# A change to a kernel

A Trainium2 kernel in raw Bass. Each change is traced through the code before it is run; then its result is given, and at the end why.

## The inputs

From the reference program:

~~~python
kernel_name = 'mk_conv_seq_d4_conv_nchw16_r4_045031'
~~~

The reference program's inputs, by name, type and shape:

~~~text
x: float32 [16, 16, 32, 32]
L0_conv_pn_g: float32 [1024]
L0_conv_pn_b: float32 [1024]
L0_conv_Wqk_p: float32 [1024, 2048]
L0_conv_Wv_p: float32 [1024, 1024]
L0_conv_conv_p_w: float32 [128, 1, 3, 3]
L0_conv_conv_p_b: float32 [128]
L0_conv_Wout_p: float32 [1024, 1024]
L0_conv_pln_g: float32 [1024]
L0_conv_pln_b: float32 [1024]
L0_conv_Wqk_w: float32 [1024, 2048]
L0_conv_wn_g: float32 [16384]
L0_conv_wn_b: float32 [16384]
L0_conv_Wv_w: float32 [16384, 1024]
L0_conv_conv_w_w: float32 [128, 1, 3, 3]
L0_conv_conv_w_b: float32 [128]
L0_conv_Wout_w: float32 [1024, 16384]
L1_conv_w1: float32 [16, 16, 3, 3]
L1_conv_b1: float32 [16]
L1_conv_w2: float32 [16, 16, 3, 3]
L1_conv_b2: float32 [16]
L2_conv_w1: float32 [16, 16, 3, 3]
L2_conv_b1: float32 [16]
L2_conv_w2: float32 [16, 16, 3, 3]
L2_conv_b2: float32 [16]
L3_conv_alpha_param: float32 []
L3_conv_beta_param: float32 []
~~~

## The kernel

This version passes the check below. Parts that the changes do not touch are left out, as marked.

~~~python
from contextlib import ExitStack
import concourse.bass as bass
from concourse import mybir
F32 = mybir.dt.float32
FR = mybir.dt.float32r
ALU = mybir.AluOpType
ACT = mybir.ActivationFunctionType
AX = mybir.AxisListType
P = 128
B, C, S = 16, 16, 32
HEADS = 8
PS = 8
PPW = S // PS
TOK = B * PPW * PPW
PD = PS * PS * C
WD = S * S * C
DH = PD // HEADS
KC = PD // P
TT = TOK // P
NBLK = TT * HEADS
BL = B // TT
G = 4
RG = S // G
WP = S + 2
ROWF = WP * B
ROW = S * B
NSLOT = 4
SLOTF = KC * 1024
HALFF = SLOTF // 2
PREFIX = ["q", "V0", "V1", "V2", "V3", "V4", "k", "V5", "V6", "V7", "v", "wq", "V8", "V9", "wk", "V10", "o",
          "V11", "V12", "V13", "V14", "V15"]
NV = WD // P // KC
NO = WD // 1024
STEPS = 10
NCH = 4
CC = C // NCH
HALF = ROW // 2
SLOTS = STEPS * NCH
LOOP_FROM = NCH + 3
LOOPS = (SLOTS + 1 - LOOP_FROM) // NCH
LOOP_END = LOOP_FROM + NCH * LOOPS
LN_EPS, D_EPS, DT = 1e-5, 1e-6, 0.01
LN2 = 0.6931471805599453
NCONV = 4
WB = 8
EDGES = (0, 8, 16, 24, 28, 32)
SLOTS_OF = (4, 8, 12, 14, 16)
WAVES = len(SLOTS_OF)
NPIECE = 4
QUAD = 32
def columns(w, layer):
    return (0 if w == 0 else EDGES[w] - 1 - layer), (S if w == WAVES - 1 else EDGES[w + 1] - 1 - layer)
CONV_INSIDE = {4: (0, 0), 5: (0, 1), 6: (0, 2), 7: (0, 3), 8: (1, 0), 9: (1, 1), 10: (1, 2), 11: (1, 3),
               12: (2, 1), 13: (2, 3), 14: (3, 1), 15: (3, 3)}
CONV_AFTER = {11: [(2, 0)], 12: [(2, 2)], 13: [(3, 0)], 14: [(3, 2)], 15: [(4, layer) for layer in range(NCONV)]}
CONV_ORDER = [c for s_ in range(NO) for c in ([CONV_INSIDE[s_]] if s_ in CONV_INSIDE else []) + CONV_AFTER.get(s_, [])]
assert CONV_ORDER == [(w, layer) for w in range(WAVES) for layer in range(NCONV)]
def halo_rows(eng, copy, shifts, w, layer, source, waits, halo_sem):
    a_, b_ = columns(w, layer)
    src, halo = source
    at = slice(a_ * B, b_ * B)
    cols = lambda part, g0, g1, dw: src[part, g0:g1, a_ + dw:b_ + dw, :].rearrange("p g w b -> p g (w b)")
    for semaphore, count in waits:
        eng.wait_ge(semaphore, count)
    for dw in shifts:
        copy(halo[dw * QUAD:(dw + 1) * QUAD, 1:G, at], cols(slice(P - QUAD, P), 0, G - 1, dw)).then_inc(halo_sem, 1)
    for n, dw in enumerate(shifts):
        eng.wait_ge(halo_sem, (w * NCONV + layer) * 2 * len(shifts) + n + 1)
        copy(halo[dw * QUAD:dw * QUAD + C, 0:G - 1, at], cols(slice(0, C), 1, G, dw)).then_inc(halo_sem, 1)
def parts(x):
    return [(2, S)] if x < NCH - 1 else [(2, S // 2 + 1), (S // 2 + 1, S)]
def chunk_bank(x, half):
    return 4 + x if half or x < NCH - 1 else 2
def conv_done(w, layer):
    return w * NCONV // 2 + layer // 2 + 1
PARAMS = [("pn_g", KC), ("pn_b", KC), ("pln_g", KC), ("pln_b", KC), ("wn_g", P), ("wn_b", P),
          ("cp_w", 9), ("cp_b", 1), ("cw_w", KC), ("cw_b", KC), ("conv_b", NCONV), ("alpha", 1), ("beta", 1),
          ("ident", P), ("mask", P), ("pool", P)]
COL, _at = {}, 0
for _n, _w in PARAMS:
    COL[_n] = (_at, _at + _w)
    _at += _w
NPARAM = _at
UX = ((1, "SV"), (-1, "-SV"))
UY = ((0, "2DV"), (1, "DV"), (-1, "DV"))
UXY = ((2, "DS"), (1, "2DS"), (-1, "-2DS"), (-2, "-DS"))
UYY = ((0, "6DD"), (1, "4DD"), (-1, "4DD"), (2, "DD"), (-2, "DD"))
UXX = ((0, "-2SS"), (2, "SS"), (-2, "SS"))
MATS = ["SV", "-SV", "DV", "2DV", "SS", "-2SS", "DS", "2DS", "-2DS", "-DS", "DD", "4DD", "6DD"]
NF = (S - 2) * B
EDGE_BANK = (3, 4, 0, 1)
NVM = 2 * len(MATS) * P
def build(nc, x_patch, x_window, x_conv, params, wqk_p, wv_p, wout_p, wqk_w, wv_w, wout_w,
          conv_band, conv_halo, vmats, edge, out):
    with ExitStack() as ctx:
        def sb(name, cols):
            return ctx.enter_context(nc.sbuf_tensor(name, [P, cols], F32))
        def sem(name):
            return ctx.enter_context(nc.semaphore(name))
        with ExitStack() as shared:
            vmr = shared.enter_context(nc.sbuf_tensor("vmr", [P, NVM], FR))
            u_parts = shared.enter_context(nc.sbuf_tensor("u_parts", [P, 2 * NCH * ROWF], FR))
        ring = sb("ring", NSLOT * SLOTF)
        prm = sb("prm", NPARAM)
# ... lines 105 to 109 left out
        reg_c = sb("reg_c", 2048)
# ... lines 111 to 115 left out
        bank = ctx.enter_context(nc.psum_tensor("bank", [P, 8, 512], F32))
        def par(name):
            a, b = COL[name]
            return prm[:, a:b]
        ident = par("ident")
        pick = par("mask")
        slot = [ring[:, r * SLOTF:(r + 1) * SLOTF].rearrange("p (k n) -> p k n", k=KC) for r in range(NSLOT)]
        half = [ring[:, r * HALFF:(r + 1) * HALFF].rearrange("p (k n) -> p k n", k=KC) for r in range(2 * NSLOT)]
# ... lines 124 to 135 left out
        xa4 = xa[:, :].rearrange("p (g w b) -> p g w b", g=G, b=B)
        xb4 = reg_d[:, :].rearrange("p (g w b) -> p g w b", g=G, b=B)
        at = [0]
        def sm(cols):
            at[0] += cols
            return small[:, at[0] - cols:at[0]]
# ... lines 142 to 150 left out
        dt_ab, five_ab, ten_ab = (sm(2) for _ in range(3))
        neg_b, mid = (sm(1) for _ in range(2))
# ... lines 153 to 159 left out
        ve = {n: sem("ve_" + n) for n in (
            "order", "consts", "patch_centred", "fl", "pool_sums", "win_sums", "win_centred", "win_sq_sums", "xw", "pl_sums",
            "pl_sq_sums", "pln", "negmax", "prob", "pf", "dsl", "stage", "conv", "bank_turn", "img",
            "clip1", "clipxy", "clip2", "num", "slope", "outer", "cross", "kh", "diff", "clipd", "u", "scales", "fin", "halo", "u_in")}
        ac = {n: sem("ac_" + n) for n in (
            "order", "patch_sq", "patch_std", "fl", "win_sq", "win_std", "pl_std", "qkv", "vt", "exp", "pt", "rows",
            "wwk", "wv", "conv", "p2", "sqr", "sqxy", "lnw", "psq", "w15", "lnd", "inv", "end_k", "up_h", "ends", "x3", "pad", "hi", "hi_first", "halo", "u_in")}
        po = {n: sem("po_" + n) for n in ("zero", "bandz", "pick", "padz", "lo", "lo_first", "cxy", "m", "absum", "hn")}
        ld_last, st_out = [sem(f"ld_last{n}") for n in range(NPIECE)], sem("st_out")
        block = ctx.enter_context(nc.Block())
        CB = (RG + 2) * C
# ... lines 171 to 173 left out
        def halo_source(layer):
            return (xa4, halo_of[0]) if layer % 2 == 0 else (xb4, halo_of[1])
        def halo_waits(w, layer):
            if layer == 0:
                return [(ve["stage"], SLOTS_OF[w]), (po["zero"], 4)]
            before = ve if layer % 2 == 0 else ac
            return [(before["conv"], conv_done(w, layer - 1))]
        la = [NVM + 2 * NCH * ROWF]
        def arena(cols):
            la[0] += cols
            return ring[:, la[0] - cols:la[0]]
        u = [reg_a[:, x * ROWF:(x + 1) * ROWF] for x in range(3)] + [reg_g[:, 0:ROWF]]
        u3 = lambda c: u[c].rearrange("p (w b) -> p w b", b=B)
        x3 = arena(NCH * ROW).rearrange("p (x n) -> p x n", x=NCH)
        edge_m = arena(P)
        dual = lambda cols: [arena(cols) for _ in range(2)]
        u_hi = [u_parts[:, c * ROWF:(c + 1) * ROWF] for c in range(NCH)]
        u_lo = [u_parts[:, (NCH + c) * ROWF:(NCH + c + 1) * ROWF] for c in range(NCH)]
        u_in = lambda c: u[c][:, B:(S + 1) * B]
        u_half = lambda c, half: u[c][:, B + half * HALF:B + (half + 1) * HALF]
        FIRST, SECOND = slice(0, B + HALF), slice(B + HALF, ROWF)
        fld = dual(5 * NF)
        p2, cxy, mxy, slope = dual(NF), dual(NF), dual(NF), dual(NF)
        ab, abs_ = dual(2 * NF), dual(NF)
        num = dual(2 * NF)
        lnw, den = dual(NF), dual(2 * NF)
        kh = dual(2 * NF)
# ... lines 201 to 203 left out
        def bank_set(q):
            return 5 - 5 * q
        def fields_in(q, n, m=1):
            return bank[:, bank_set(q) + n:bank_set(q) + n + m, 0:NF]
        def mat(name, first):
            n = MATS.index(name) + (0 if first else len(MATS))
            return vmr[:, n * P:(n + 1) * P]
        def half_ready(eng, k, h):
            eng.wait_ge(ld_half[2 * (k % NSLOT) + h], 16 * (k // NSLOT + 1))
        k1 = len(PREFIX)
        thin_kinds = [kind for kind in PREFIX if kind[0] in "Vw"]
        U_W = 2 * (max(thin_kinds.index("wq"), thin_kinds.index("wk")) + 1)
        U_V = 2 * len(thin_kinds)
        U_ALL = U_V + 2 * NO
        def released(k, h):
            kind = PREFIX[k] if k < k1 else None
            if kind in ("q", "k", "v"):
                return pe["qkv"], 4 * ("q", "k", "v").index(kind) + 2 * (h + 1)
            if kind == "o":
                return pe["out"], 2 * (h + 1)
            return pe["slot_used"], 2 * (thin_kinds.index(kind) if kind else len(thin_kinds) + k - k1) + h + 1
# ... lines 225 to 266 left out
        def _(te):
            def all_sum(dst, src, ready, value, signal):
                te.wait_ge(ready, value)
                te.matmul(dst, ones[:, :], src, start=True, stop=True).then_inc(pe[signal], 1)
# ... lines 271 to 287 left out
            def thin(k, lhs, b_, n0, start, stop, pieces=False, inside=None):
                for c in range(KC):
                    if inside and c == (KC // NPIECE if pieces else KC // 2):
                        conv(*inside)
                    if pieces and c % (KC // NPIECE) == 0:
                        te.wait_ge(ld_last[c // (KC // NPIECE)], 16)
                    if not pieces and c % (KC // 2) == 0:
                        half_ready(te, k, c // (KC // 2))
                    for j in range(4):
                        ins = te.matmul(bank[32 * j:32 * j + 32, b_, n0:n0 + 256], lhs(c),
                                        slot[k % NSLOT][:, c, 256 * j:256 * j + 256],
                                        start=start and c == 0, stop=stop and c == KC - 1, skip_group_check=True)
                    if c % (KC // 2) == KC // 2 - 1:
                        ins.then_inc(pe["slot_used"], 1)
            def v_slot(s):
                k = PREFIX.index(f"V{s}")
                thin(k, lambda c: xw[:, (s * KC + c) * B:(s * KC + c) * B + 2 * B], 7, 0, s == 0, False)
            def keep_busy(times):
                for _ in range(times):
                    te.matmul(bank[:, 6, :], ones[:, :], prm[:, 0:512], start=True, stop=True)
# ... lines 308 to 323 left out
            def w_slot(kind):
                te.wait_ge(ve["pln"], 1)
                thin(PREFIX.index(kind), lambda c: pln[:, c * 2 * B:(c + 1) * 2 * B], 6, 256 * ("wq", "wk").index(kind), True, True)
# ... lines 327 to 397 left out
            for n in range(11, NV):
                v_slot(n)
            def conv(w, layer):
                a_, b_ = columns(w, layer)
                src, halo = halo_source(layer)
                n = (b_ - a_) * B
                out_ = lambda g0, g1: bank[:, layer % 2, g0 * n:g1 * n]
                if layer == 0:
                    te.wait_ge(ve["stage"], SLOTS_OF[w])
                    if w:
                        te.wait_ge(ac["conv"], conv_done(w - 1, NCONV - 2))
                elif layer % 2:
                    te.wait_ge(ac["conv"], conv_done(w, layer - 1))
                    if layer == 1 and w:
                        te.wait_ge(ve["conv"], conv_done(w - 1, NCONV - 1))
                else:
                    te.wait_ge(ve["conv"], conv_done(w, layer - 1))
                for dw in range(3):
                    te.matmul(out_(0, G), bands[:, layer * 3 + dw, C:C + P], src[:, :, a_ + dw:b_ + dw, :],
                              start=(dw == 0), stop=False, skip_group_check=True)
                te.wait_ge(ac["halo"], 2 * (w * NCONV + layer + 1))
                te.wait_ge(ve["halo"], 4 * (w * NCONV + layer + 1))
                te.matmul(out_(0, G - 1), hmats[0:6 * C, layer, :], halo[0:6 * C, 0:G - 1, a_ * B:b_ * B],
                          start=False, stop=True, skip_group_check=True)
                te.matmul(out_(G - 1, G), hmats[0:6 * C, layer + NCONV, :], halo[0:6 * C, G - 1, a_ * B:b_ * B],
                          start=False, stop=True, skip_group_check=True).then_inc(pe["conv"], 1)
            def chunk_rows(x, g, half):
                w0 = half * S // 2
                return te.matmul(bank[QUAD * g:QUAD * (g + 1), chunk_bank(x, half), (1 - half) * HALF:(2 - half) * HALF],
                                 pick[:, x * QUAD:(x + 1) * QUAD],
                                 xa4[:, g, 1 + w0:1 + w0 + S // 2, :], start=True, stop=True, skip_group_check=True)
            for s_ in range(NO):
                i, m = s_ // NSLOT, s_ % NSLOT
                te.wait_ge(ve["bank_turn"], s_ + 1)
                if s_ == G:
                    te.wait_ge(ld_band, 16 * (RG + 9))
                thin(k1 + s_, lambda c: wft[:, c * 2 * B:(c + 1) * 2 * B], 4 + m, 0, True, True, s_ == NO - 1, CONV_INSIDE.get(s_))
                for w, layer in CONV_AFTER.get(s_, ()):
                    conv(w, layer)
                if s_ == NO - 2:
                    te.wait_ge(po["pick"], 1)
                    te.wait_ge(ve["conv"], conv_done(2, NCONV - 1))
                    for x in range(NCH):
                        te.wait_ge(ve["bank_turn"], NO + min(x, 2) + 1)
                        for g in range(G):
                            ins = chunk_rows(x, g, 0)
                        ins.then_inc(pe["chunk"], 1)
            te.wait_ge(ac["u_in"], NCH)
            te.wait_ge(ve["bank_turn"], NO + NSLOT)
            for x in range(NCH):
                if x == 0:
                    te.wait_ge(ve["conv"], conv_done(WAVES - 1, NCONV - 1))
                for g in range(G):
                    ins = chunk_rows(x, g, 1)
                ins.then_inc(pe["chunk"], 1)
            def stencil(dst, part, first, terms, high):
                p3 = part.rearrange("p (w b) -> p w b", b=B)
                for n, (off, m) in enumerate(terms):
                    last = te.matmul(dst[:, 0:NF], mat(m, first), p3[:, 2 + off:S + off, :],
                                     start=(high and n == 0), stop=(not high and n == len(terms) - 1))
                return last
            def fields(k, c, first, reuse):
                b1 = bank_set((c + 1) % 2)
                if first and c == 0:
                    te.wait_ge(ac["u_in"], NCH + 2)
                    te.wait_ge(ve["u_in"], 2)
                te.wait_ge(ac["hi"], k)
                if reuse:
                    te.wait_ge(ve["num"], k - 2)
                stencil(bank[:, b1 + 2, :], u_hi[c], first, UXY, True)
                te.wait_ge(po["lo"], k)
                stencil(bank[:, b1 + 2, :], u_lo[c], first, UXY, False)
                if reuse:
                    te.wait_ge(ve["kh"], k - 2)
                for n, terms in enumerate((UX, UY)):
                    stencil(bank[:, b1 + n, :], u_hi[c], first, terms, True)
                    ins = stencil(bank[:, b1 + n, :], u_lo[c], first, terms, False)
                ins.then_inc(pe["fld1"], 1)
                if reuse or c:
                    te.wait_ge(ve["clip2"], k - 1)
                for n, terms in enumerate((UYY, UXX)):
                    stencil(bank[:, 3 + n, :], u_hi[c], first, terms, True)
                    ins = stencil(bank[:, 3 + n, :], u_lo[c], first, terms, False)
                ins.then_inc(pe["fld2"], 1)
            te.wait_ge(ld_vm, 16)
            te.wait_ge(ac["hi_first"], NCH)
            te.wait_ge(po["lo_first"], NCH)
            for c in range(NCH):
                fields(c + 1, c, True, c >= 2)
            with te.Fori(1, STEPS) as i:
                for c in range(NCH):
                    fields(i * NCH + (c + 1), c, False, True)
            te.wait_ge(ld_edge, 16)
# ... lines 491 to 500 left out
        def _(v):
            n_order = [0]
            def then(ins):
                n_order[0] += 1
                ins.then_inc(ve["order"], 1)
                v.wait_ge(ve["order"], n_order[0])
            def kb(row, k):
                return row.unsqueeze(1).to_broadcast([P, k, row.shape[1]])
# ... lines 509 to 628 left out
            then(v.tensor_scalar(reg_b[:, 0:64], ones[:, 0:64], ds[:, 0:1], None, ALU.mult))
            v.tensor_scalar(reg_b[:, 64:128], ones[:, 0:64], ds[:, 1:2], None, ALU.mult).then_inc(ve["dsl"], 1)
            v.wait_ge(pe["ds"], 1)
            for t in range(TT):
# ... lines 633 to 635 left out
            v.wait_ge(ld_img, 16)
            v.wait_ge(po["zero"], 1)
            for t in range(TT):
                tr = reg_b[:, 1024 * (1 - t):1024 * (2 - t)].rearrange("p (w n) -> p w n", n=32)
                then(v.transpose(tr, rows[:, t, :].rearrange("p (r w c) -> p w r c", r=2, w=S)))
                then(v.tensor_tensor(tr, tr, kb(dst[:, t * 32:(t + 1) * 32], S), ALU.mult))
                xv = xa4[:, :, 1:S + 1, t * BL:(t + 1) * BL].rearrange("p g w b -> p w g b")
                v.tensor_tensor(xv, xv, tr.rearrange("p w (g b) -> p w g b", b=BL), ALU.add).then_inc(ve["img"], 1)
            v.wait_ge(ac["wv"], 1)
            wv_s, w0, t1, t2 = (reg_b[:, 256 * n:256 * n + 256] for n in range(4))
# ... lines 646 to 653 left out
            v.wait_ge(ve["img"], TT)
            v.tensor_tensor(wft, t1, t2, ALU.add).then_inc(ve["bank_turn"], NSLOT)
            def conv(w, layer):
                a_, b_ = columns(w, layer)
                v.wait_ge(pe["conv"], w * NCONV + layer + 1)
                xv = xa4[:, :, 1 + a_:1 + b_, :]
                v.scalar_tensor_tensor(
                    xv, bank[:, layer % 2, 0:G * (b_ - a_) * B].rearrange("p (g w b) -> p g w b", g=G, b=B),
                    par("conv_b")[:, layer:layer + 1], xv, ALU.add, ALU.add).then_inc(ve["conv"], 1)
            def halo_and_conv(w, layer):
                halo_rows(v, v.tensor_copy, (1, 2), w, layer, halo_source(layer), halo_waits(w, layer), ve["halo"])
                if layer % 2:
                    conv(w, layer)
            for s_ in range(NO):
                i, m = s_ // NSLOT, s_ % NSLOT
                if s_ in CONV_INSIDE:
                    halo_and_conv(*CONV_INSIDE[s_])
                v.wait_ge(pe["slot_used"], U_V + 2 * (s_ + 1))
                tr = reg_b[:, 1024 + 256 * m:1024 + 256 * (m + 1)]
                v.transpose(tr, bank[:, 4 + m, 0:256]).then_inc(ve["bank_turn"], 1)
                v.wait_ge(ve["bank_turn"], s_ + NSLOT + 1)
                if i < G - 1:
                    xv = xa4[:, m, 1 + WB * i:1 + WB * (i + 1), :]
                    got = tr.rearrange("p (w b) -> p w b", b=2 * B)[:, :, 0:B]
                else:
                    c0 = EDGES[3 + m // 2]
                    xv = xa4[:, m % 2 * 2:m % 2 * 2 + 2, 1 + c0:1 + c0 + WB // 2, :]
                    got = tr.rearrange("p (g w b) -> p g w b", g=2, b=2 * B)[:, :, :, 0:B]
                v.tensor_tensor(xv, xv, got, ALU.add).then_inc(ve["stage"], 1)
                for w, layer in CONV_AFTER.get(s_, ()):
                    halo_and_conv(w, layer)
            def f(par_, n, m=1):
                return fld[par_][:, n * NF:(n + m) * NF]
            def slot_step(k, q, c, new, old, first=False):
                n = 1 - q
                if old:
                    v.wait_ge(po["m"], k - 1)
                    v.wait_ge(ac["sqxy"], k - 1)
                    v.tensor_tensor(num[n][:, 0:NF], mxy[n], fields_in(n, 2)[:, 0, :], ALU.subtract).then_inc(ve["num"], 1)
                if new:
                    v.wait_ge(pe["fld1"], k)
                    v.tensor_scalar(f(q, 0, 2).rearrange("p (x n) -> p x n", x=2), fields_in(q, 0, 2), 10.0, -10.0,
                                    ALU.min, ALU.max).then_inc(ve["clip1"], 1)
                    v.tensor_scalar(fields_in(q, 2)[:, 0, :], fields_in(q, 2)[:, 0, :], 10.0, -10.0,
                                    ALU.min, ALU.max).then_inc(ve["clipxy"], 1)
                    v.wait_ge(pe["fld2"], k)
                    v.tensor_scalar(f(q, 3, 2).rearrange("p (x n) -> p x n", x=2), bank[:, 3:5, 0:NF], 10.0, -10.0,
                                    ALU.min, ALU.max).then_inc(ve["clip2"], 1)
                if old:
                    v.wait_ge(ve["num"], k - 1)
                    v.wait_ge(po["hn"], k - 1)
                    v.wait_ge(ac["inv"], k - 1)
                    v.tensor_tensor(kh[n].rearrange("p (x n) -> p x n", x=2), num[n].rearrange("p (x n) -> p x n", x=2),
                                    fields_in(n, 0, 2), ALU.mult).then_inc(ve["kh"], 1)
                if new:
                    v.wait_ge(ac["sqr"], k)
                    v.scalar_tensor_tensor(slope[q], fields_in(q, 1)[:, 0, :], 1.0, p2[q],
                                           ALU.add, ALU.add).then_inc(ve["slope"], 1)
                    v.wait_ge(ve["clip2"], k)
                    v.scalar_tensor_tensor(ab[q].rearrange("p (x n) -> p x n", x=2), fields_in(q, 0, 2), 1.0,
                                           f(q, 3, 2).rearrange("p (x n) -> p x n", x=2),
                                           ALU.add, ALU.mult).then_inc(ve["outer"], 1)
                    v.wait_ge(po["cxy"], k)
                    v.wait_ge(ve["clipxy"], k)
                    v.scalar_tensor_tensor(cxy[q], cxy[q], -2.0, fields_in(q, 2)[:, 0, :],
                                           ALU.mult, ALU.mult).then_inc(ve["cross"], 1)
                if not old:
                    return
                v.wait_ge(ac["ends"], k - 1)
                v.scalar_tensor_tensor(dif, end_k[n], ten_ab[:, 0:1], end_h[n],
                                       ALU.min, ALU.add).then_inc(ve["diff"], 1)
                v.wait_ge(ve["diff"], k - 1)
                v.tensor_scalar(dif, dif, mid, DT, ALU.subtract, ALU.min).then_inc(ve["clipd"], 1)
                v.wait_ge(ve["clipd"], k - 1)
                if first and k - 1 <= NCH:
                    v.wait_ge(ac["x3"], k - 1)
                inner = u[c][:, 2 * B:S * B]
                v.scalar_tensor_tensor(inner, dif, -DT, inner, ALU.max, ALU.add).then_inc(ve["u"], 1)
            for n in ("alpha", "beta"):
                then(v.scalar_tensor_tensor(par(n), par(n), -1.0, par(n), ALU.mult, ALU.max))
            then(v.tensor_scalar(dt_ab, prm[:, COL["alpha"][0]:COL["beta"][1]], DT, None, ALU.mult))
            then(v.tensor_scalar(five_ab, dt_ab, 5.0, None, ALU.mult))
            then(v.tensor_scalar(ten_ab, five_ab, 2.0, None, ALU.mult))
            then(v.tensor_scalar(neg_b, dt_ab[:, 1:2], -1.0, None, ALU.mult))
            v.tensor_tensor(mid, five_ab[:, 0:1], five_ab[:, 1:2], ALU.add).then_inc(ve["scales"], 1)
            for x in range(1, NCH, 2):
                v.wait_ge(pe["chunk"], NCH + x + 1)
                v.tensor_copy(u_half(x, 1), bank[:, 4 + x, 0:HALF]).then_inc(ve["u_in"], 1)
            v.wait_ge(ve["scales"], 1)
            def finish(x):
                v.wait_ge(ac["x3"], x + 1)
                x3c = x3[:, x, :].rearrange("p (w b) -> p w b", b=B)
                for n, (a_, b_) in enumerate(parts(x)):
                    v.wait_ge(pe["edge"], x + n + 1)
                    got = bank[:, EDGE_BANK[x] + n, 0:(b_ - a_) * B].rearrange("p (w b) -> p w b", b=B)
                    inner = x3c[:, a_ - 1:b_ - 1, :]
                    v.scalar_tensor_tensor(inner, got, 0.7, inner, ALU.mult, ALU.add).then_inc(ve["fin"], 1)
                    w0, w1 = (0 if a_ == 2 else S - 1), (S if b_ == S else 1)
                    step, from_ = max(w1 - w0 - 1, 1), (b_ - a_ - 1 if a_ > 2 else 0)
                    rim = x3c[:, w0:w1:step, :]
                    v.scalar_tensor_tensor(rim, got[:, from_::max(b_ - a_ - 1, 1), :] if w1 - w0 > 1 else got[:, from_:from_ + 1, :], 0.7,
                                           rim, ALU.mult, ALU.add).then_inc(ve["fin"], 1)
# ... lines 756 to 766 left out
        def _(a):
            a.dma_start(prm[:, :], params).then_inc(ld_prm, 16)
            nc.scalar.preload_act_table_set("sqrt_and_others")
            a.wait_ge(ve["consts"], 1)
# ... lines 771 to 782 left out
            for n in range(4):
# ... lines 784 to 790 left out
                a.activation(reg_c[:, n * 512:(n + 1) * 512], bank[:, 4 + n % 2, :], ACT.Copy).then_inc(ac["qkv"], 1)
            a.wait_ge(po["zero"], 1)
            a.dma_start(xa4[:, :, 1:S + 1, :], x_conv.rearrange("p (g w b) -> p g w b", g=G, b=B)).then_inc(ld_img, 16)
            for n in range(4):
                a.wait_ge(pe["qkv"], 4 + n + 1)
                a.activation(reg_d[:, n * 512:(n + 1) * 512], bank[:, 4 + n % 2, :], ACT.Copy).then_inc(ac["qkv"], 1)
            for n in range(4):
                a.wait_ge(pe["qkv"], 8 + n + 1)
                h, t = n // 2, n % 2
                a.activation(v_tok[:, t, h * 512:(h + 1) * 512], bank[:, 4 + n % 2, :], ACT.Copy).then_inc(ac["qkv"], 1)
            for n in range(4):
                a.wait_ge(pe["vt"], n + 1)
                a.activation(reg_f[:, n * 512:(n + 1) * 512], bank[:, 4 + n % 2, :], ACT.Copy).then_inc(ac["vt"], 1)
            a.wait_ge(ve["negmax"], 1)
            for i in range(NBLK):
                a.activation(prob[:, i, :], prob[:, i, :], ACT.Exp, bias=negmax[:, i:i + 1],
                             accum_out=psum_exp[:, i:i + 1]).then_inc(ac["exp"], 1)
            for n in range(4):
                a.wait_ge(pe["pt"], n + 1)
                a.activation(reg_b[:, n * 512:(n + 1) * 512], bank[:, 4 + n % 2, :], ACT.Copy).then_inc(ac["pt"], 1)
            a.wait_ge(pe["slot_used"], U_W)
            a.wait_ge(pe["attn"], 4)
            a.activation(reg_b[:, 0:256], bank[:, 6, 256:512], ACT.Copy).then_inc(ac["wwk"], 1)
            a.wait_ge(ve["dsl"], 1)
            a.activation(wexp, logit, ACT.Exp).then_inc(ac["wwk"], 1)
            for n in range(4):
                a.wait_ge(pe["out"], n + 1)
                h, t = n // 2, n % 2
                a.activation(rows[:, t, h * 512:(h + 1) * 512], bank[:, 4 + n % 2, :], ACT.Copy).then_inc(ac["rows"], 1)
            a.wait_ge(pe["slot_used"], U_V)
            a.wait_ge(ve["img"], TT)
            a.activation(reg_b[:, 0:256], bank[:, 7, 0:256], ACT.Copy).then_inc(ac["wv"], 1)
            nc.scalar.preload_act_table_set("natural_log_exp_and_others")
            for w, layer in CONV_ORDER:
                a_, b_ = columns(w, layer)
                if (w, layer) == (WAVES - 1, 0):
                    a.wait_ge(po["padz"], 2)
                    for x in range(NCH):
                        a.wait_ge(pe["chunk"], x + 1)
                        a.activation(u_half(x, 0), bank[:, chunk_bank(x, 0), HALF:2 * HALF], ACT.Copy).then_inc(ac["u_in"], 1)
                halo_rows(a, lambda o, i: a.activation(o, i, ACT.Copy), (0,), w, layer, halo_source(layer),
                          halo_waits(w, layer), ac["halo"])
                if (w, layer) == (WAVES - 1, NCONV - 1):
                    a.wait_ge(pe["slot_used"], U_ALL)
                    a.wait_ge(ac["u_in"], NCH)
                    for x in range(NCH):
                        a.activation(u_hi[x][:, FIRST], u[x][:, FIRST], ACT.Copy).then_inc(ac["hi_first"], 1)
                if layer % 2:
                    continue
                a.wait_ge(pe["conv"], w * NCONV + layer + 1)
                a.activation(xb4[:, :, 1 + a_:1 + b_, :],
                             bank[:, layer % 2, 0:G * (b_ - a_) * B].rearrange("p (g w b) -> p g w b", g=G, b=B),
                             ACT.Relu, bias=par("conv_b")[:, layer:layer + 1]).then_inc(ac["conv"], 1)
            def u_there(c):
                a.wait_ge(ac["u_in"], NCH + c // 2 + 1)
                if c % 2:
                    a.wait_ge(ve["u_in"], c // 2 + 1)
            def pad(k, c):
                a.wait_ge(ve["u"], k)
                a.activation(u3(c)[:, 1:S + 1:S - 1, :], u3(c)[:, 2:S:S - 3, :], ACT.Copy).then_inc(ac["pad"], 1)
            def high(k, c, later):
                if not later:
                    u_there(c)
                    a.activation(u_hi[c][:, SECOND], u[c][:, SECOND], ACT.Copy).then_inc(ac["hi"], 1)
                    return
                pad(k - NCH, c)
                a.wait_ge(ac["pad"], k - NCH)
                a.wait_ge(pe["fld2"], k - NCH)
                a.activation(u_hi[c][:, B:(S + 1) * B], u_in(c), ACT.Copy).then_inc(ac["hi"], 1)
            def slot_step(k, q, new, old, c, first=False):
                n = 1 - q
                if new:
                    a.wait_ge(ve["clip1"], k)
                    a.activation(p2[q], fld[q][:, 0:NF], ACT.Square).then_inc(ac["p2"], 1)
                    a.activation(fields_in(q, 0, 2), fld[q][:, 0:2 * NF].rearrange("p (x n) -> p x n", x=2),
                                 ACT.Square).then_inc(ac["sqr"], 1)
                if c is not None:
                    high(k + 2, c, not first or k + 2 > NCH)
                if old:
                    a.wait_ge(ve["kh"], k - 1)
                    a.activation(up_h[n], kh[n][:, NF:2 * NF], ACT.Relu, bias=5.0, scale=-1.0).then_inc(ac["up_h"], 1)
                    a.activation(end_k[n], kh[n][:, 0:NF], ACT.Relu, bias=five_ab[:, 0:1],
                                 scale=dt_ab[:, 0:1]).then_inc(ac["end_k"], 1)
                    a.wait_ge(ac["up_h"], k - 1)
                    a.wait_ge(ac["end_k"], k - 1)
                    a.activation(end_h[n], up_h[n], ACT.Relu, bias=ten_ab[:, 1:2],
                                 scale=neg_b).then_inc(ac["ends"], 1)
                if not new:
                    return
                a.wait_ge(ve["cross"], k)
                a.activation(fields_in(q, 2)[:, 0, :], fields_in(q, 2)[:, 0, :], ACT.Square).then_inc(ac["sqxy"], 1)
                a.wait_ge(ve["slope"], k)
                a.activation(lnw[q], slope[q], ACT.Ln, bias=D_EPS).then_inc(ac["lnw"], 1)
                a.activation(den[q][:, 0:NF], slope[q], ACT.Square).then_inc(ac["psq"], 1)
                a.wait_ge(ac["lnw"], k)
                a.activation(den[q][:, NF:2 * NF], lnw[q], ACT.Exp, bias=LN2, scale=1.5).then_inc(ac["w15"], 1)
                a.wait_ge(ac["psq"], k)
                a.wait_ge(ac["w15"], k)
                a.activation(den[q], den[q], ACT.Ln, bias=D_EPS).then_inc(ac["lnd"], 1)
                a.wait_ge(ve["outer"], k)
                a.wait_ge(ac["lnd"], k)
                a.activation(fields_in(q, 0, 2), den[q].rearrange("p (x n) -> p x n", x=2), ACT.Exp,
                             scale=-1.0).then_inc(ac["inv"], 1)
                if first and k <= NCH:
                    a.activation(x3[:, k - 1, :], u_in(k - 1), ACT.Copy, scale=0.3).then_inc(ac["x3"], 1)
            for x in (0, 2):
                a.wait_ge(pe["chunk"], NCH + x + 1)
                a.activation(u_half(x, 1), bank[:, 4 + x, 0:HALF], ACT.Copy).then_inc(ac["u_in"], 1)
            for x in range(2):
                high(x + 1, x, False)
            a.wait_ge(ve["scales"], 1)
            for k in range(1, LOOP_FROM):
                slot_step(k, k % 2, True, k > 1, (k + 1) % NCH, True)
            with a.Fori(1, LOOPS + 1) as i:
                for m in range(NCH):
                    slot_step(i * NCH + (m + 3), (m + 3) % 2, True, True, (m + 4) % NCH)
# ... lines 907 to 909 left out
        def _(p):
            p.memset(xa[:, :], 0.0).then_inc(po["zero"], 1)
            p.wait_ge(pe["scores"], 4)
            p.memset(reg_d[:, :], 0.0).then_inc(po["zero"], 1)
            p.wait_ge(ve["img"], TT)
            p.memset(bands, 0.0).then_inc(po["bandz"], 1)
            p.wait_ge(po["bandz"], 1)
            for r in range(RG):
                p.dma_start(bands[r * C:(r + 1) * C, :, r * C:(r + 3) * C],
                            conv_band.rearrange("c (m n) -> c m n", n=3 * C)).then_inc(ld_band, 16)
            p.wait_ge(pe["slot_used"], U_V)
            p.memset(hmats, 0.0).then_inc(po["bandz"], 1)
            p.wait_ge(po["bandz"], 2)
            halo_src = conv_halo.rearrange("c (s m n) -> c s m n", s=2, n=C)
            for dw in range(3):
                q0, shift = dw * QUAD, slice(dw * C, (dw + 1) * C)
                p.dma_start(hmats[q0 + C:q0 + 2 * C, 0:NCONV, 0:C], halo_src[shift, 0]).then_inc(ld_band, 16)
                p.dma_start(hmats[q0 + C:q0 + 2 * C, NCONV:, 0:C], halo_src[shift, 0]).then_inc(ld_band, 16)
                p.dma_start(hmats[q0:q0 + C, 0:NCONV, P - C:P], halo_src[shift, 1]).then_inc(ld_band, 16)
            p.memset(reg_e[:, :], 0.0).then_inc(po["zero"], 1)
            p.wait_ge(ve["pf"], 4)
            p.memset(reg_f[:, :], 0.0).then_inc(po["zero"], 1)
            p.tensor_copy(pick.rearrange("p (x r c) -> p x r c", x=NCH, c=CC),
                          ident.rearrange("p (r x c) -> p x r c", x=NCH, c=CC)).then_inc(po["pick"], 1)
            p.memset(reg_a[:, :], 0.0).then_inc(po["padz"], 1)
            p.memset(reg_g[:, :], 0.0).then_inc(po["padz"], 1)
            p.wait_ge(pe["slot_used"], U_ALL)
            p.dma_start(vmr[:, :], vmats).then_inc(ld_vm, 16)
            p.wait_ge(ac["hi_first"], NCH)
            p.wait_ge(ac["halo"], 2 * WAVES * NCONV)
            p.wait_ge(ve["halo"], 4 * WAVES * NCONV)
            for x in range(NCH):
                p.tensor_tensor(u_lo[x][:, FIRST], u[x][:, FIRST], u_hi[x][:, FIRST].bitcast(F32),
                                ALU.subtract).then_inc(po["lo_first"], 1)
            def low(k, c, later=True):
                p.wait_ge(ac["hi"], k)
                at = slice(B, (S + 1) * B) if later else SECOND
                p.tensor_tensor(u_lo[c][:, at], u[c][:, at], u_hi[c][:, at].bitcast(F32),
                                ALU.subtract).then_inc(po["lo"], 1)
            def slot_step(k, q, c, new, old, after, later=True):
                n = 1 - q
                if old:
                    if after:
                        p.wait_ge(ve["u"], k - 2)
                    p.wait_ge(ve["cross"], k - 1)
                    p.tensor_tensor(abs_[n], ab[n][:, 0:NF], ab[n][:, NF:2 * NF], ALU.add).then_inc(po["absum"], 1)
                    p.wait_ge(po["absum"], k - 1)
                    p.tensor_tensor(num[n][:, NF:2 * NF], abs_[n], cxy[n], ALU.add).then_inc(po["hn"], 1)
                if new:
                    p.wait_ge(ve["clip1"], k)
                    p.tensor_tensor(cxy[q], fld[q][:, 0:NF], fld[q][:, NF:2 * NF], ALU.mult).then_inc(po["cxy"], 1)
                    p.wait_ge(ve["clip2"], k)
                    p.tensor_tensor(mxy[q], fld[q][:, 3 * NF:4 * NF], fld[q][:, 4 * NF:5 * NF], ALU.mult).then_inc(po["m"], 1)
                if c is not None:
                    low(k + 2, c, later)
            for x in range(2):
                low(x + 1, x, False)
            for k in range(1, LOOP_FROM):
                slot_step(k, k % 2, (k + 1) % NCH, True, k > 1, k > 2, k + 2 > NCH)
            with p.Fori(1, LOOPS + 1) as i:
                for m in range(NCH):
                    slot_step(i * NCH + (m + 3), (m + 3) % 2, (m + 4) % NCH, True, True, True)
            for k in range(LOOP_END, SLOTS + 2):
                slot_step(k, k % 2, None, k <= SLOTS, True, True)
    return nc
def vertical_operators(np):
    sv = np.eye(S) * 2 + np.eye(S, k=1) + np.eye(S, k=-1)
    dv = np.eye(S, k=1) - np.eye(S, k=-1)
    edge = np.eye(S)
    edge[0], edge[S - 1] = edge[1], edge[S - 2]
    ops = {"SV": sv / 8, "DV": dv / 8, "SS": sv @ sv / 64, "DS": dv @ sv / 64, "DD": dv @ dv / 64}
    def op(name):
        factor = name[:-2]
        return {"": 1, "-": -1}.get(factor) or int(factor), ops[name[-2:]]
    four = lambda m: np.kron(m.T, np.eye(CC))
    mats = [four(op(n)[0] * op(n)[1]) for n in MATS] + [four(op(n)[0] * op(n)[1] @ edge) for n in MATS]
    return (np.concatenate(mats, 1).astype(np.float32), four(edge).astype(np.float32))
def kernel(**inputs):
# ... lines 988 to 995 left out
    d["x_window"] = x.transpose(2, 3, 1, 0).reshape(P, P * B)
    d["x_conv"] = x.reshape(B, C, G, RG, S).transpose(3, 1, 2, 4, 0).reshape(P, G * ROW)
    L0 = {k[len("L0_conv_"):]: v for k, v in a.items() if k.startswith("L0_conv_")}
    d["wqk_p"], d["wv_p"], d["wout_p"] = L0["Wqk_p"], L0["Wv_p"], L0["Wout_p"]
    d["wqk_w"] = L0["Wqk_w"].reshape(32, 4, KC, 2, PD).transpose(3, 1, 0, 2, 4).reshape(2, P, SLOTF)
    d["wv_w"] = L0["Wv_w"].reshape(P, NV, SLOTF).transpose(1, 0, 2)
    by_wave = L0["Wout_w"].reshape(4, KC, 32, G, 4, 2, 4, 8, C)
    last_wave = by_wave[:, :, :, :, :, :, 3].reshape(4, KC, 32, 2, 2, 4, 2, 2, 4, C)
    d["wout_w"] = np.concatenate([by_wave[:, :, :, :, :, :, 0:3].transpose(6, 3, 0, 2, 1, 4, 7, 5, 8).reshape(NO - G, P, SLOTF),
                                  last_wave.transpose(7, 3, 0, 2, 1, 5, 4, 8, 6, 9).reshape(G, P, SLOTF)])
    by_quadrant = lambda t: np.broadcast_to(t.reshape(1, 4, 32).transpose(0, 2, 1)[:, :, None, :], (4, 32, 2, 4)).reshape(P, KC)
    conv_w = np.stack([a[f"L{l}_conv_w{i}"] for l in (1, 2) for i in (1, 2)])
    conv_b = np.stack([a[f"L{l}_conv_b{i}"] for l in (1, 2) for i in (1, 2)])
    d["conv_band"] = conv_w[:, :, :, ::-1, :].transpose(2, 0, 4, 3, 1).reshape(C, 3 * NCONV * 3 * C)
    d["conv_halo"] = conv_w[:, :, :, 0::2, :].transpose(4, 2, 3, 0, 1).reshape(3 * C, 2 * NCONV * C)
    tok = np.arange(P)
    rows = tok // 4
    pooled_at = np.arange(P) % 32
    cols = {
# ... lines 1015 to 1020 left out
        "conv_b": np.tile(conv_b.T, (RG, 1)),
# ... lines 1022 to 1031 left out
    for n in ("x_patch", "x_window", "x_conv", "params", "wqk_p", "wv_p", "wout_p", "wqk_w", "wv_w", "wout_w",
# ... lines 1033 to 1035 left out
        args.append(nc.dram_tensor(n, arrays[n].shape, F32, kind="ExternalInput").ap())
    args.append(nc.dram_tensor("out", (NCH * P, ROW), F32, kind="ExternalOutput").ap())
# ... lines 1038 to 1042 left out
~~~

## The check

Each version is built for the chip and then run in the instruction-level simulator with its race detector on. The run must end, and the outputs must be finite and agree with the reference within bounds. A version can fail by a data race, a semaphore race, a deadlock, NaN or inf, wrong values, a read of memory that it has not written, or a refusal by the build. The simulator fills memory that was never written with NaN and refuses most reads of bytes that still belong to an earlier tile.

## Change 1, to the kernel above

~~~diff
--- before.py
+++ after.py
@@ -34,7 +34,7 @@
 STEPS = 10
 NCH = 4
 CC = C // NCH
-HALF = ROW // 2
+EARLY = 24
 SLOTS = STEPS * NCH
 LOOP_FROM = NCH + 3
 LOOPS = (SLOTS + 1 - LOOP_FROM) // NCH
@@ -42,17 +42,18 @@
 LN_EPS, D_EPS, DT = 1e-5, 1e-6, 0.01
 LN2 = 0.6931471805599453
 NCONV = 4
-WB = 8
-EDGES = (0, 8, 16, 24, 28, 32)
-SLOTS_OF = (4, 8, 12, 14, 16)
+WS = 2
+EDGES = (0, 6, 12, 18, 24, 28, 32)
+SLOTS_OF = tuple(e // WS for e in EDGES[1:])
 WAVES = len(SLOTS_OF)
 NPIECE = 4
 QUAD = 32
 def columns(w, layer):
     return (0 if w == 0 else EDGES[w] - 1 - layer), (S if w == WAVES - 1 else EDGES[w + 1] - 1 - layer)
-CONV_INSIDE = {4: (0, 0), 5: (0, 1), 6: (0, 2), 7: (0, 3), 8: (1, 0), 9: (1, 1), 10: (1, 2), 11: (1, 3),
-               12: (2, 1), 13: (2, 3), 14: (3, 1), 15: (3, 3)}
-CONV_AFTER = {11: [(2, 0)], 12: [(2, 2)], 13: [(3, 0)], 14: [(3, 2)], 15: [(4, layer) for layer in range(NCONV)]}
+CONV_INSIDE = {3: (0, 0), 4: (0, 1), 5: (0, 2), 6: (1, 0), 7: (1, 1), 8: (1, 2), 9: (2, 0), 10: (2, 1), 11: (2, 2),
+               12: (3, 0), 13: (3, 2), 14: (4, 0), 15: (4, 3)}
+CONV_AFTER = {5: [(0, 3)], 8: [(1, 3)], 11: [(2, 3)], 12: [(3, 1)], 13: [(3, 3)], 14: [(4, 1), (4, 2)],
+              15: [(5, layer) for layer in range(NCONV)]}
 CONV_ORDER = [c for s_ in range(NO) for c in ([CONV_INSIDE[s_]] if s_ in CONV_INSIDE else []) + CONV_AFTER.get(s_, [])]
 assert CONV_ORDER == [(w, layer) for w in range(WAVES) for layer in range(NCONV)]
 def halo_rows(eng, copy, shifts, w, layer, source, waits, halo_sem):
@@ -69,6 +70,8 @@
         copy(halo[dw * QUAD:dw * QUAD + C, 0:G - 1, at], cols(slice(0, C), 1, G, dw)).then_inc(halo_sem, 1)
 def parts(x):
     return [(2, S)] if x < NCH - 1 else [(2, S // 2 + 1), (S // 2 + 1, S)]
+def early_columns(half):
+    return (EARLY, S) if half else (0, EARLY)
 def chunk_bank(x, half):
     return 4 + x if half or x < NCH - 1 else 2
 def conv_done(w, layer):
@@ -190,8 +193,9 @@
         u_hi = [u_parts[:, c * ROWF:(c + 1) * ROWF] for c in range(NCH)]
         u_lo = [u_parts[:, (NCH + c) * ROWF:(NCH + c + 1) * ROWF] for c in range(NCH)]
         u_in = lambda c: u[c][:, B:(S + 1) * B]
-        u_half = lambda c, half: u[c][:, B + half * HALF:B + (half + 1) * HALF]
-        FIRST, SECOND = slice(0, B + HALF), slice(B + HALF, ROWF)
+        u_half = lambda c, half: u[c][:, B + early_columns(half)[0] * B:B + early_columns(half)[1] * B]
+        FIRST, SECOND = slice(0, B + EARLY * B), slice(B + EARLY * B, ROWF)
+        chunk_cols = lambda half: slice((S - EARLY) * B, ROW) if half == 0 else slice(0, (S - EARLY) * B)
         fld = dual(5 * NF)
         p2, cxy, mxy, slope = dual(NF), dual(NF), dual(NF), dual(NF)
         ab, abs_ = dual(2 * NF), dual(NF)
@@ -422,26 +426,29 @@
                 te.matmul(out_(G - 1, G), hmats[0:6 * C, layer + NCONV, :], halo[0:6 * C, G - 1, a_ * B:b_ * B],
                           start=False, stop=True, skip_group_check=True).then_inc(pe["conv"], 1)
             def chunk_rows(x, g, half):
-                w0 = half * S // 2
-                return te.matmul(bank[QUAD * g:QUAD * (g + 1), chunk_bank(x, half), (1 - half) * HALF:(2 - half) * HALF],
+                w0, w1 = early_columns(half)
+                return te.matmul(bank[QUAD * g:QUAD * (g + 1), chunk_bank(x, half), chunk_cols(half)],
                                  pick[:, x * QUAD:(x + 1) * QUAD],
-                                 xa4[:, g, 1 + w0:1 + w0 + S // 2, :], start=True, stop=True, skip_group_check=True)
+                                 xa4[:, g, 1 + w0:1 + w1, :], start=True, stop=True, skip_group_check=True)
+            def chunk_first(x):
+                te.wait_ge(ve["bank_turn"], NO + min(x, 2) + 1)
+                for g in range(G):
+                    ins = chunk_rows(x, g, 0)
+                ins.then_inc(pe["chunk"], 1)
             for s_ in range(NO):
                 i, m = s_ // NSLOT, s_ % NSLOT
                 te.wait_ge(ve["bank_turn"], s_ + 1)
-                if s_ == G:
+                if s_ == SLOTS_OF[0]:
                     te.wait_ge(ld_band, 16 * (RG + 9))
                 thin(k1 + s_, lambda c: wft[:, c * 2 * B:(c + 1) * 2 * B], 4 + m, 0, True, True, s_ == NO - 1, CONV_INSIDE.get(s_))
+                if s_ == NO - 1:
+                    te.wait_ge(po["pick"], 1)
+                    te.wait_ge(ve["conv"], conv_done(WAVES - 2, NCONV - 1))
+                    chunk_first(0)
                 for w, layer in CONV_AFTER.get(s_, ()):
                     conv(w, layer)
-                if s_ == NO - 2:
-                    te.wait_ge(po["pick"], 1)
-                    te.wait_ge(ve["conv"], conv_done(2, NCONV - 1))
-                    for x in range(NCH):
-                        te.wait_ge(ve["bank_turn"], NO + min(x, 2) + 1)
-                        for g in range(G):
-                            ins = chunk_rows(x, g, 0)
-                        ins.then_inc(pe["chunk"], 1)
+                    if w == WAVES - 1 and layer + 1 < NCH:
+                        chunk_first(layer + 1)
             te.wait_ge(ac["u_in"], NCH)
             te.wait_ge(ve["bank_turn"], NO + NSLOT)
             for x in range(NCH):
@@ -458,7 +465,9 @@
                 return last
             def fields(k, c, first, reuse):
                 b1 = bank_set((c + 1) % 2)
-                if first and c == 0:
+                if first:
+                    te.wait_ge(po["lo_first"], c + 1)
+                if first and c == 1:
                     te.wait_ge(ac["u_in"], NCH + 2)
                     te.wait_ge(ve["u_in"], 2)
                 te.wait_ge(ac["hi"], k)
@@ -481,7 +490,6 @@
                 ins.then_inc(pe["fld2"], 1)
             te.wait_ge(ld_vm, 16)
             te.wait_ge(ac["hi_first"], NCH)
-            te.wait_ge(po["lo_first"], NCH)
             for c in range(NCH):
                 fields(c + 1, c, True, c >= 2)
             with te.Fori(1, STEPS) as i:
@@ -660,6 +668,13 @@
                 v.scalar_tensor_tensor(
                     xv, bank[:, layer % 2, 0:G * (b_ - a_) * B].rearrange("p (g w b) -> p g w b", g=G, b=B),
                     par("conv_b")[:, layer:layer + 1], xv, ALU.add, ALU.add).then_inc(ve["conv"], 1)
+            for n in ("alpha", "beta"):
+                then(v.scalar_tensor_tensor(par(n), par(n), -1.0, par(n), ALU.mult, ALU.max))
+            then(v.tensor_scalar(dt_ab, prm[:, COL["alpha"][0]:COL["beta"][1]], DT, None, ALU.mult))
+            then(v.tensor_scalar(five_ab, dt_ab, 5.0, None, ALU.mult))
+            then(v.tensor_scalar(ten_ab, five_ab, 2.0, None, ALU.mult))
+            then(v.tensor_scalar(neg_b, dt_ab[:, 1:2], -1.0, None, ALU.mult))
+            v.tensor_tensor(mid, five_ab[:, 0:1], five_ab[:, 1:2], ALU.add).then_inc(ve["scales"], 1)
             def halo_and_conv(w, layer):
                 halo_rows(v, v.tensor_copy, (1, 2), w, layer, halo_source(layer), halo_waits(w, layer), ve["halo"])
                 if layer % 2:
@@ -672,13 +687,8 @@
                 tr = reg_b[:, 1024 + 256 * m:1024 + 256 * (m + 1)]
                 v.transpose(tr, bank[:, 4 + m, 0:256]).then_inc(ve["bank_turn"], 1)
                 v.wait_ge(ve["bank_turn"], s_ + NSLOT + 1)
-                if i < G - 1:
-                    xv = xa4[:, m, 1 + WB * i:1 + WB * (i + 1), :]
-                    got = tr.rearrange("p (w b) -> p w b", b=2 * B)[:, :, 0:B]
-                else:
-                    c0 = EDGES[3 + m // 2]
-                    xv = xa4[:, m % 2 * 2:m % 2 * 2 + 2, 1 + c0:1 + c0 + WB // 2, :]
-                    got = tr.rearrange("p (g w b) -> p g w b", g=2, b=2 * B)[:, :, :, 0:B]
+                xv = xa4[:, :, 1 + WS * s_:1 + WS * (s_ + 1), :]
+                got = tr.rearrange("p (g w b) -> p g w b", g=G, b=2 * B)[:, :, :, 0:B]
                 v.tensor_tensor(xv, xv, got, ALU.add).then_inc(ve["stage"], 1)
                 for w, layer in CONV_AFTER.get(s_, ()):
                     halo_and_conv(w, layer)
@@ -729,16 +739,9 @@
                     v.wait_ge(ac["x3"], k - 1)
                 inner = u[c][:, 2 * B:S * B]
                 v.scalar_tensor_tensor(inner, dif, -DT, inner, ALU.max, ALU.add).then_inc(ve["u"], 1)
-            for n in ("alpha", "beta"):
-                then(v.scalar_tensor_tensor(par(n), par(n), -1.0, par(n), ALU.mult, ALU.max))
-            then(v.tensor_scalar(dt_ab, prm[:, COL["alpha"][0]:COL["beta"][1]], DT, None, ALU.mult))
-            then(v.tensor_scalar(five_ab, dt_ab, 5.0, None, ALU.mult))
-            then(v.tensor_scalar(ten_ab, five_ab, 2.0, None, ALU.mult))
-            then(v.tensor_scalar(neg_b, dt_ab[:, 1:2], -1.0, None, ALU.mult))
-            v.tensor_tensor(mid, five_ab[:, 0:1], five_ab[:, 1:2], ALU.add).then_inc(ve["scales"], 1)
             for x in range(1, NCH, 2):
                 v.wait_ge(pe["chunk"], NCH + x + 1)
-                v.tensor_copy(u_half(x, 1), bank[:, 4 + x, 0:HALF]).then_inc(ve["u_in"], 1)
+                v.tensor_copy(u_half(x, 1), bank[:, 4 + x, chunk_cols(1)]).then_inc(ve["u_in"], 1)
             v.wait_ge(ve["scales"], 1)
             def finish(x):
                 v.wait_ge(ac["x3"], x + 1)
@@ -821,20 +824,21 @@
             a.wait_ge(ve["img"], TT)
             a.activation(reg_b[:, 0:256], bank[:, 7, 0:256], ACT.Copy).then_inc(ac["wv"], 1)
             nc.scalar.preload_act_table_set("natural_log_exp_and_others")
+            def image_first(x):
+                if x == 0:
+                    a.wait_ge(po["padz"], 2)
+                    a.wait_ge(pe["slot_used"], U_ALL)
+                a.wait_ge(pe["chunk"], x + 1)
+                a.activation(u_half(x, 0), bank[:, chunk_bank(x, 0), chunk_cols(0)], ACT.Copy).then_inc(ac["u_in"], 1)
+                for y in () if x == 0 else (x - 1,) if x < NCH - 1 else (x - 1, x):
+                    a.wait_ge(ac["u_in"], y + 1)
+                    a.activation(u_hi[y][:, FIRST], u[y][:, FIRST], ACT.Copy).then_inc(ac["hi_first"], 1)
             for w, layer in CONV_ORDER:
                 a_, b_ = columns(w, layer)
-                if (w, layer) == (WAVES - 1, 0):
-                    a.wait_ge(po["padz"], 2)
-                    for x in range(NCH):
-                        a.wait_ge(pe["chunk"], x + 1)
-                        a.activation(u_half(x, 0), bank[:, chunk_bank(x, 0), HALF:2 * HALF], ACT.Copy).then_inc(ac["u_in"], 1)
                 halo_rows(a, lambda o, i: a.activation(o, i, ACT.Copy), (0,), w, layer, halo_source(layer),
                           halo_waits(w, layer), ac["halo"])
-                if (w, layer) == (WAVES - 1, NCONV - 1):
-                    a.wait_ge(pe["slot_used"], U_ALL)
-                    a.wait_ge(ac["u_in"], NCH)
-                    for x in range(NCH):
-                        a.activation(u_hi[x][:, FIRST], u[x][:, FIRST], ACT.Copy).then_inc(ac["hi_first"], 1)
+                if w == WAVES - 1:
+                    image_first(layer)
                 if layer % 2:
                     continue
                 a.wait_ge(pe["conv"], w * NCONV + layer + 1)
@@ -893,10 +897,9 @@
                              scale=-1.0).then_inc(ac["inv"], 1)
                 if first and k <= NCH:
                     a.activation(x3[:, k - 1, :], u_in(k - 1), ACT.Copy, scale=0.3).then_inc(ac["x3"], 1)
-            for x in (0, 2):
-                a.wait_ge(pe["chunk"], NCH + x + 1)
-                a.activation(u_half(x, 1), bank[:, 4 + x, 0:HALF], ACT.Copy).then_inc(ac["u_in"], 1)
             for x in range(2):
+                a.wait_ge(pe["chunk"], NCH + 2 * x + 1)
+                a.activation(u_half(2 * x, 1), bank[:, 4 + 2 * x, chunk_cols(1)], ACT.Copy).then_inc(ac["u_in"], 1)
                 high(x + 1, x, False)
             a.wait_ge(ve["scales"], 1)
             for k in range(1, LOOP_FROM):
@@ -935,10 +938,10 @@
             p.memset(reg_g[:, :], 0.0).then_inc(po["padz"], 1)
             p.wait_ge(pe["slot_used"], U_ALL)
             p.dma_start(vmr[:, :], vmats).then_inc(ld_vm, 16)
-            p.wait_ge(ac["hi_first"], NCH)
             p.wait_ge(ac["halo"], 2 * WAVES * NCONV)
             p.wait_ge(ve["halo"], 4 * WAVES * NCONV)
-            for x in range(NCH):
+            def low_first(x):
+                p.wait_ge(ac["hi_first"], x + 1)
                 p.tensor_tensor(u_lo[x][:, FIRST], u[x][:, FIRST], u_hi[x][:, FIRST].bitcast(F32),
                                 ALU.subtract).then_inc(po["lo_first"], 1)
             def low(k, c, later=True):
@@ -963,7 +966,11 @@
                 if c is not None:
                     low(k + 2, c, later)
             for x in range(2):
-                low(x + 1, x, False)
+                low_first(x)
+            low(1, 0, False)
+            low_first(2)
+            low(2, 1, False)
+            low_first(3)
             for k in range(1, LOOP_FROM):
                 slot_step(k, k % 2, (k + 1) % NCH, True, k > 1, k > 2, k + 2 > NCH)
             with p.Fori(1, LOOPS + 1) as i:
@@ -999,10 +1006,8 @@
     d["wqk_p"], d["wv_p"], d["wout_p"] = L0["Wqk_p"], L0["Wv_p"], L0["Wout_p"]
     d["wqk_w"] = L0["Wqk_w"].reshape(32, 4, KC, 2, PD).transpose(3, 1, 0, 2, 4).reshape(2, P, SLOTF)
     d["wv_w"] = L0["Wv_w"].reshape(P, NV, SLOTF).transpose(1, 0, 2)
-    by_wave = L0["Wout_w"].reshape(4, KC, 32, G, 4, 2, 4, 8, C)
-    last_wave = by_wave[:, :, :, :, :, :, 3].reshape(4, KC, 32, 2, 2, 4, 2, 2, 4, C)
-    d["wout_w"] = np.concatenate([by_wave[:, :, :, :, :, :, 0:3].transpose(6, 3, 0, 2, 1, 4, 7, 5, 8).reshape(NO - G, P, SLOTF),
-                                  last_wave.transpose(7, 3, 0, 2, 1, 5, 4, 8, 6, 9).reshape(G, P, SLOTF)])
+    by_slot = L0["Wout_w"].reshape(4, KC, 32, G, 4, 2, NO, WS, C)
+    d["wout_w"] = by_slot.transpose(6, 0, 2, 1, 4, 3, 7, 5, 8).reshape(NO, P, SLOTF)
     by_quadrant = lambda t: np.broadcast_to(t.reshape(1, 4, 32).transpose(0, 2, 1)[:, :, None, :], (4, 32, 2, 4)).reshape(P, KC)
     conv_w = np.stack([a[f"L{l}_conv_w{i}"] for l in (1, 2) for i in (1, 2)])
     conv_b = np.stack([a[f"L{l}_conv_b{i}"] for l in (1, 2) for i in (1, 2)])
~~~

### Trace

1. The diff, hunk by hunk.
 - Constants: `HALF` becomes `EARLY = 24`. There are six waves, `EDGES = (0, 6, 12, 18, 24, 28, 32)`, `SLOTS_OF = (3, 6, 9, 12, 14, 16)`, and new `CONV_INSIDE`/`CONV_AFTER`.
 - `early_columns`, `u_half`, `FIRST`/`SECOND`, `chunk_cols`: the image is split 24/8.
 - PE: `chunk_rows` and `chunk_first` (banks 4, 5, 6, 2), the `ld_band` wait at slot 3, and chunks interleaved with wave 5.
 - `fields`: `lo_first` is waited per chunk; the `u_in` waits move to `c == 1`.
 - Vector: the scale ops move ahead of the slot loop; staging takes two columns of all groups.
 - ACT: `image_first`, and reordered second halves.
 - Pool: `low_first` interleaved with `low`.
 - Host: new `wout_w` order.

2. Convolution order. Slots 3, 4, 5 give (0,0), (0,1), (0,2), then (0,3). Slots 6–8 and 9–11 repeat that for waves 1 and 2. Slot 12 gives (3,0),(3,1); 13 gives (3,2),(3,3); 14 gives (4,0),(4,1),(4,2); 15 gives (4,3) and wave 5. The assert holds.

3. Does any wave start before its columns are staged? Wave 0 layer 0 covers columns 0..4 and reads through column 5; three slots stage 0..5. On Vector, stage 3 is issued at the end of s_=2, and (0,0) is inside slot 3. Wave 4 layer 0 covers 23..26 and reads through 27; stage 14 gives 0..27, and it runs inside slot 14. Wave 5 waits for 16, reached after s_=15. Widths: 6 columns give 4·6·16 = 384, and wave 5 layer 3 covers 24..31 for 512. Every output fits one bank.

4. Can new staging collide with conv reads? Staging of slot s writes columns 2s and 2s+1. Wave 1 layer 0 reads 4..11 while slot 6 writes 12, 13: disjoint. Layer 1 of wave 0 writes up to column 3, while layer 0 of wave 1 starts reading at 4. Layer 3 of wave 0 writes 0..1, and layer 2 of wave 1 reads from 2. Halo columns for layer 0 of adjacent waves are [0,5) and [5,11). Later layers wait on `before["conv"]`, which PE reached only after the earlier matmuls. These shapes hold for all edges.

5. Weight order against `got`. A transposed block has partition 32j+p and index n = 32·block+p, so blocks must be (g, w), with row-low and channel inside p. The new `transpose(6, 0, 2, 1, 4, 3, 7, 5, 8)` yields NO, (4, 32), KC, j, G, WS, row-low, C. The count is 4·4·2·2·16 = 1024 per KC, so SLOTF. `got` is `g=G, b=2 * B`, giving [P, 4, 2, 16], equal to `xv`. The values land in the same places.

6. `ld_band` at slot 3 precedes (0,0). The Pool loads need `ve["img"]` and `U_V`, both already reached. Pool then passes to `zero` 4 and `pick` without needing any later PE slot. No cycle.

7. Early chunk banks. Does `chunk_first(x)` overwrite a bank that Vector still reads? `bank_turn` starts at 4 and is s_+5 after transpose s_. Chunk 0 waits for 17, i.e. s_=12 on bank 4; chunk 1 for 18 (bank 5); chunk 2 for 19 (bank 6). Chunk 3 uses bank 2, not written by slots. Moving size is 24·16 = 384, columns 128:512. Source columns are 0..23; the wait is `conv_done(4, 3)` = 10, and (4,3) writes 20..23. Wave 5 writes xa at 26..31 and 24..31 only, staging at 30, 31. Nothing overlaps.

8. Progress at slot 15. PE runs (4,3) inside the slot; Vector does (4,3) before waiting for the slot, so count 10 arrives. PE then runs chunk 0, conv (5,0), chunk 1, (5,1), chunk 2, (5,2), chunk 3, (5,3). ACT runs halo (5,0), image 0, relu (5,0); halo (5,1), image 1; halo (5,2), image 2, relu (5,2); halo (5,3), image 3. Image x needs `chunk` x+1, issued after conv (5,x-1), whose halos and relu ACT has already issued. No circle.

9. Writing `u_hi` inside the ring's bytes: `image_first(0)` waits `pe["slot_used"], U_ALL`, so all ring reads are over before the first write. `u_hi[y]` waits `u_in` y+1. The `hi_first` increments come for y = 0, 1, 2, 3, total 4. FIRST covers 0:400 and SECOND 400:544. `u_half` fills 16:400 and 400:528; `padz` 2 supplies the edges. All bytes are written before use.

10. Second halves. PE waits `ac["u_in"], NCH`, so ACT has read all first halves, and `bank_turn` 20 frees bank 7. Columns 0:128 of banks 4..7 match the readers' `chunk_cols(1)`. The Trainium skill's PSUM page says two engines on one bank and quadrant collide even at disjoint columns; each bank's earlier reader is waited for.

11. `fields(1, 0)` no longer waits `u_in` 6 or `ve["u_in"]` 2. Is bank 4 still being read when the second derivative is written there? It uses banks 0, 1, 2, 3, 4. Bank 4 is read by ACT for chunk 0, `u_in` 5. PE waits `ac["hi"], 1`, and `high(1, 0)` first waits `u_in` 5, so that read is complete. Bank 2's reader is covered by `u_in` 4; banks 0 and 1 by the last conv waits. `fields(2, 1)` takes 5, 6, 7 and waits `u_in` 6 and `ve["u_in"]` 2. Closed.

12. Pool order: first 0, first 1, low 1, first 2, low 2, first 3. Low 1 needs `hi` 1, which needs PE second chunks and no Pool result beyond `pick`/`padz`. Fields for c=0 need `lo_first` 1 and `lo` 1. For c=3, `lo_first` 4 precedes Pool's slot steps, and `low(4, 3)` comes in step k=2. Halo totals are 48 and 96, equal to six waves' increments.

13. Moved scale ops write alpha and beta in place at prm columns 318 and 319. `keep_busy` on PE reads `prm[:, 0:512]`; can it still run? The last printed PE work before the slot loop is `v_slot(11..15)`, with no `keep_busy` after. Vector has waited `ac["wv"]`, which waited `U_V`; the skill's TensorE page says matmuls complete in program order. Those reads are over. `then` chains the small dependent ops, and `scales` is still waited for before use.

14. Removed name `HALF`: every printed use is replaced. `small` allocations and the ring are unchanged in size.

15. The riskiest new access is `fields(1, 0)` writing bank 4 before the old `u_in` waits; `high(1, 0)` behind `ac["hi"]` 1 closes it. Next is the alpha write against `keep_busy`, closed by `U_V`. No fault was found in order, layout or counts, so the forecast is a pass, with some doubt left for the omitted lines.

Verdict before the run: it passes the check (chance of passing: 86 in 100).

### Result

The version passed the check. It also gave the right result on a Trainium2 chip.

## Why change 1 passed

A near version failed with a data race:

~~~text
RaceCondition: Single-core race (core 0)
READ(reg_c) without proper synchronization with prior op WRITE(reg_c) which is Pool instruction #7, but this READ is only synchronized with Pool instructions through #5.
Prior Instruction I-3751 :  PL Memset wait:S[ve_img]>=2 out=[dt.float32@reg_c_set:[[2048, 128], [1, 1920]]] mode=Const constant=0  update:S[po_bandz]++1
Current Instruction I-1295 :  PE Matmult wait:S[ve_stage]>=3 out=[dt.float32@bank_set:[[4096, 128], [1, 320]]] in=[dt.float32@xa_set:[[2176, 128], [544, 4], [1, 80]], dt.float32@reg_c_set+16:[[2048, 128], [1, 128]]] start_tensor_calc=True stop_tensor_calc=False tile_size=(128, 128) tile_position=(0, 0) 
~~~

From that version to this one:

~~~diff
--- before.py
+++ after.py
@@ -439,5 +439,5 @@
                 i, m = s_ // NSLOT, s_ % NSLOT
                 te.wait_ge(ve["bank_turn"], s_ + 1)
-                if s_ == G:
+                if s_ == SLOTS_OF[0]:
                     te.wait_ge(ld_band, 16 * (RG + 9))
                 thin(k1 + s_, lambda c: wft[:, c * 2 * B:(c + 1) * 2 * B], 4 + m, 0, True, True, s_ == NO - 1, CONV_INSIDE.get(s_))
~~~

The easiest thing to break was the first convolution. The change moves `(0, 0)` from slot 4 to slot 3, and `conv` itself has no wait for the weights. The only guard is `te.wait_ge(ld_band, 16 * (RG + 9))`, now under `if s_ == SLOTS_OF[0]`, i.e. slot 3, ahead of the `thin` call that contains `conv(0, 0)`. Its count is 16·17 = 272: eight `bands` DMAs and nine `hmats` DMAs. Pool issues the `bands` DMAs only after `p.wait_ge(po["bandz"], 1)`, so the wait also orders PE behind the memset.

The near version kept `if s_ == G`. G is 4, so slot 3 ran the convolution with no such wait. Its message fits: the Matmult waits for `ve_stage` >= 3, writes 320 columns (4 groups · 5 columns · 16), and reads `reg_c_set+16`, the `C` offset of `bands[..., C:C + P]`. The prior write is Pool's memset that increments `po_bandz`, and PE was synchronised only through Pool instruction #5. In the kernel before the change, `(0, 0)` sat in slot 4, so `s_ == G` protected it.

The rule comes from the code and the message: a cross-engine read needs a wait covering its writer. That version's effect on a chip was not run.

The trace in hindsight. Step 6 decided it, in one line: "`ld_band` at slot 3 precedes (0,0)". That is the same line the near version left behind; the step did not recount the 272 or note that `conv` has no wait of its own on `ld_band`. The other counts hold: `bank_turn` 17, 18 and 19, `conv_done` 10, halo totals 48 and 96, parameter columns 318 and 319. Step 6's path through `ve["pf"]`, step 9's ring lifetimes beside the halo buffers and step 13's claim that no `keep_busy` follows rest partly on left-out lines. The pass leaves no simulator-visible fault there, and the chip result was right for the run made.

To carry over. When a change moves the first consumer to an earlier loop trip, check that a wait guarded by a trip number moves with it, and that it still precedes the first read and covers every writer of those bytes.
